# A change to a kernel

A Trainium2 kernel in raw Bass. Each change is traced through the code before it is run; then its result is given, and at the end why.

## The inputs

From the reference program:

~~~python
kernel_name = 'mk_xattn_ffn_d2_seqx_r8_94c3e8'
~~~

The reference program's inputs, by name, type and shape:

~~~text
x: float32 [2, 512, 128]
ctx_1024: float32 [2, 77, 128]
fside_Bx16_0: float32 [2, 16]
L0_xattn_ln1_w: float32 [128]
L0_xattn_ln1_b: float32 [128]
L0_xattn_ln2_w: float32 [128]
L0_xattn_ln2_b: float32 [128]
L0_xattn_Wq: float32 [128, 1024]
L0_xattn_Wkv: float32 [128, 2048]
L0_xattn_Wout: float32 [1024, 128]
L0_ffn_Ws: float32 [128, 8]
L0_ffn_bs: float32 [8]
L0_ffn_W1: float32 [8, 128, 512]
L0_ffn_b1: float32 [8, 512]
L0_ffn_W2: float32 [8, 512, 128]
L0_ffn_b2: float32 [8, 128]
L1_xattn_Wq: float32 [128, 128]
L1_xattn_bq: float32 [128]
L1_xattn_Wk: float32 [128, 128]
L1_xattn_bk: float32 [128]
L1_xattn_Wv: float32 [128, 128]
L1_xattn_bv: float32 [128]
L1_ffn_router_weight: float32 [32, 128]
L1_ffn_router_bias: float32 [32]
L1_ffn_gate_w: float32 [32, 64, 128]
L1_ffn_up_w: float32 [32, 64, 128]
L1_ffn_down_w: float32 [32, 128, 64]
L1_ffn_shared_gate_w: float32 [128, 128]
L1_ffn_shared_up_w: float32 [128, 128]
L1_ffn_shared_down_w: float32 [128, 128]
~~~

## The kernel

This version passes the check below. Parts that the changes do not touch are left out, as marked.

~~~python
from contextlib import ExitStack
import concourse.bass as bass
from concourse import mybir
ALU = mybir.AluOpType
ACT = mybir.ActivationFunctionType
X = mybir.AxisListType.X
F32 = mybir.dt.float32
BF16 = mybir.dt.bfloat16
I32 = mybir.dt.int32
F32R = mybir.dt.float32r
P = 128
B = 2
T = 8
TB = T // B
N = T * P
J = 77
BJ = B * J
H, DH = 16, 64
PAIRS = H // 2
JM, JR = 64, J - 64
RG = 8 * JR
NC = PAIRS + 2
HB = [6, 6, 4]
E0, F0 = 8, 512
FC = F0 // P
# ... lines 26 to 28 left out
E1, I1 = 32, 64
NG, GE = 4, 8
CH = E1 * I1 // P
CHS = CH + 1
LEAD = 6
NHU, NHW = LEAD + 2, 3
EPS = 1e-5
def block_kernel(nc, x, ctx, ctx_t, cols, f_pair, f_head, row, w_kv, wq_t, w_out, w1, w2, b2, l1w, gate, up, down,
                 out):
    es = ExitStack()
    with es:
        def sb(name, shape, dt=F32):
            return es.enter_context(nc.sbuf_tensor(name, shape, dt))
        def sem(name):
            return es.enter_context(nc.semaphore(name))
        ps = es.enter_context(nc.psum_tensor("ps", [P, 8, 512], F32))
        def bank(b, a=0, n=512, p=P):
            return ps[0:p, b, a:a + n]
        def bank16(b):
            return ps[:, b, :].bitcast(BF16)
        xs = sb("xs", [P, T, P])
        z = sb("z", [P, T, P])
        zT = sb("zT", [P, N])
        st = sb("st", [P, T, 6])
# ... lines 53 to 60 stand in the diff
        ones16 = sb("ones16", [P, P], BF16)
        ones_row = sb("ones_row", [1, P])
        tri16 = sb("tri16", [P, P], BF16)
# ... lines 64 to 67 left out
        esel = sb("esel", [3 * E1, CH * P], BF16)
        earlier = sb("earlier", [P, NG, NG])
# ... lines 70 to 72 left out
        cl = sb("cl", [P, 6 + E0 * FC])
        fp = sb("fp", [2, 2 * PAIRS])
        fh = sb("fh", [H, B])
        rw = sb("rw", [P, E0 + P + E1])
        bs_b, bv_b, rb_b = rw[:, 0:E0], rw[:, E0:E0 + P], rw[:, E0 + P:E0 + P + E1]
        wk = sb("wk", [P, H * DH])
        wv = sb("wv", [P, H * DH])
        wqT = sb("wqT", [P, PAIRS, P])
# ... lines 81 to 88 stand in the diff
        def part_of(at, size, pattern, dt=F32, **dims):
            return region[:, at:at + size].bitcast(dt).rearrange(pattern, **dims)
        stc = sb("stc", [J, B, 6])
        mvc = sb("mvc", [J, B, 2])
        rstdc = sb("rstdc", [J, B])
        zc = sb("zc", [J, B, P])
        xnT = sb("xnT", [P, BJ])
        scl = sb("scl", [P, PAIRS, B])
# ... lines 97 to 105 stand in the diff
        pe_ = part_of(0, 2 * H * J, "p (s h j) -> p s h j", s=2, h=H)
        pn = part_of(2 * H * J, 2 * H * J, "p (s k) -> p s k", s=2)
        pT = part_of(4 * H * J, 2 * NC * P, "p (s c q) -> p s c q", s=2, c=NC)
# ... lines 109 to 124 left out
        S = part_of(0, T * E0 * P // 2, "p (t e s) -> p t e s", BF16, t=T, e=E0)
# ... lines 126 to 152 left out
        wp = sb("wp", [P, TB, 3, E1], BF16)
        wT = sb("wT", [3 * E1, N], BF16)
        W = TB * P
        first = ExitStack()
# ... lines 157 to 177 stand in the diff
        consts_ready = sem("consts_ready")
        moe_consts_ready = sem("moe_consts_ready")
        dve_step = sem("dve_step")
# ... lines 181 to 183 left out
        ln_stats = sem("ln_stats")
        ln_rstd = sem("ln_rstd")
# ... lines 186 to 192 left out
        kT_ready = sem("kT_ready")
        v_done = sem("v_done")
        vmain_ready = sem("vmain_ready")
        vrem_ready = sem("vrem_ready")
        vzero = sem("vzero")
        wks_ready = sem("wks_ready")
        ks_done = sem("ks_done")
        ks_read = sem("ks_read")
        crp_ready = sem("crp_ready")
        crow_ready = sem("crow_ready")
        zT_done = sem("zT_done")
        zT_ready = sem("zT_ready")
        m_done = sem("m_done")
        m_even = sem("m_even")
        m_odd = sem("m_odd")
        u_done = sem("u_done")
        u_main = sem("u_main")
        u_rem = sem("u_rem")
        s_done = sem("s_done")
        sub_done = sem("sub_done")
# ... lines 213 to 217 left out
        pv_done = sem("pv_done")
# ... lines 219 to 241 left out
        h_done = sem("h_done")
        hg_ready = sem("hg_ready")
        y_done = sem("y_done")
# ... lines 245 to 250 stand in the diff
        s1_done = sem("s1_done")
        p1s_ready = sem("p1s_ready")
        p1_ready = sem("p1_ready")
# ... lines 254 to 272 left out
        stored = sem("stored")
        block = es.enter_context(nc.Block())
        @block.sync
# ... lines 276 to 298 stand in the diff
                  .then_inc(stored, 16)
            sp.wait_ge(stored, 16 * B)
        @block.gpsimd
        def _(pool):
            steps = [0]
            def link(ins):
                steps[0] += 1
                ins.then_inc(pool_step, 1)
                pool.wait_ge(pool_step, steps[0])
            g = nc.gpsimd
            link(g.memset(ident[:], 0.0))
            link(g.affine_select(out=ident[:], in_=ident[:], compare_op=ALU.not_equal, fill=1.0, base=0,
                                 pattern=[[-1, P]], channel_multiplier=1))
            link(g.memset(pair_sel[:], 1.0))
            link(g.affine_select(out=pair_sel[:], in_=pair_sel[:], compare_op=ALU.is_ge, fill=0.0, base=0,
                                 pattern=[[1, P]], channel_multiplier=-DH))
# ... lines 315 to 338 stand in the diff
            g.iota(slot_no[:], [[1, P]], base=1, channel_multiplier=0, allow_small_or_imprecise_dtypes=True)
            g.iota(digit_i[:], [[1, NM]], base=1, channel_multiplier=0)
            link(g.memset(earlier[:], 1.0))
            g.affine_select(out=earlier[:], in_=earlier[:], compare_op=ALU.is_gt, fill=0.0, base=0,
# ... lines 343 to 356 stand in the diff
                pool.wait_ge(exp_done, 2 * i + 2)
                if i >= 2:
                    pool.wait_ge(t_done, 3 * (i - 1))
                for j0, nj, at in ((0, JM, 0), (JM, JR, H * JM)):
                    ins = g.tensor_tensor(pn[:, s, at:at + H * nj].rearrange("p (h j) -> p h j", h=H),
# ... lines 362 to 368 stand in the diff
                link(g.tensor_copy(zp[:, part], src[:]))
                link(g.tensor_tensor(zr[:], src[:], zp[:, part], ALU.subtract))
            g.tensor_copy(zp[:, 2], zr[:]).then_inc(zp_ready, 1)
            pool.wait_ge(pr_ready, 1)
            for part in range(2):
                src = pr[:] if part == 0 else prr[:, 0]
                link(g.tensor_copy(prp[:, :, :, part], src))
                link(g.tensor_tensor(prr[:, 0], src, prp[:, :, :, part], ALU.subtract))
            g.tensor_copy(prp[:, :, :, 2], prr[:, 0]).then_inc(prp_ready, 1)
            for whole, hi, lo, name in ((gs, gate_hi, gate_lo, "gate"), (us, up_hi, up_lo, "up")):
# ... lines 379 to 387 stand in the diff
                g.tensor_tensor(z_lo[:, r], zT[:, r], z_hi[:, r].bitcast(F32), ALU.subtract).then_inc(zlo_ready, 1)
        @block.scalar
# ... lines 390 to 423 stand in the diff
                a.activation(pe_[:, s, 0:12, :], pe_[:, s, 0:12, :], ACT.Exp).then_inc(exp_done, 1)
                act.wait_ge(sub_done, 2 * i + 2)
                a.activation(pe_[:, s, 12:16, :], pe_[:, s, 12:16, :], ACT.Exp).then_inc(exp_done, 1)
            def evac(i):
                s = i % 2
                if i >= 2:
                    act.wait_ge(pv_done, i - 1)
                for k in range(3):
                    act.wait_ge(t_done, 3 * i + k + 1)
                    if k < 2:
                        a.activation(pT[:, s, 4 * k:4 * k + 4, :], bank(3 + k).rearrange("p (c q) -> p c q", c=4),
                                     ACT.Copy).then_inc(pT_ready, 1)
                    else:
# ... lines 437 to 452 stand in the diff
                act.wait_ge(st_done, t + 1)
                a.activation(ST[:, t].rearrange("p e s -> p (e s)"), bank16(3 + t % 2), ACT.Copy)\
                 .then_inc(ST_ready, 1)
            act.wait_ge(gather_done, 1)
            for half in range(2):
                a.activation(xin[:, 4 * half:4 * half + 4, :], bank(half).rearrange("p (e s) -> p e s", e=4),
                             ACT.Copy).then_inc(xin_ready, 1)
            for e in range(E0):
# ... lines 461 to 463 left out
                for f in range(FC):
                    ins = a.activation(hg[:, e % 2, f, :], bank(5 + e % 2, P * f, P), ACT.Gelu_apprx_tanh,
                                       bias=cl[:, 6 + FC * e + f:7 + FC * e + f])
# ... lines 467 to 472 left out
            for b in range(B):
                act.wait_ge(p1T_done, b + 1)
                a.activation(p1T[:, b], bank(3 + 3 * b, 0, TB * P, J), ACT.Copy).then_inc(p1T_ready, 1)
            for b in range(B):
                zcopy(b, 3)
                a.activation(z_hi[:, 512 * b:512 * b + 512], bank(b), ACT.Copy).then_inc(zhi_ready, 1)
# ... lines 479 to 494 left out
        def _(pe):
            mm = nc.tensor.matmul
            tr = nc.tensor.transpose
            pe.wait_ge(consts_ready, 1)
            pe.wait_ge(ld["fp"], 16)
            mm(bank(7, 0, 16), pair_sel[:], fp[:], start=True, stop=True).then_inc(fexp_done, 1)
# ... lines 501 to 506 left out
            pe.wait_ge(ld["wk"], 16)
            for k in range(3):
                for c in range(3 * k, min(3 * k + 3, PAIRS)):
                    ins = mm(bank(k, BJ * (c - 3 * k), BJ), wk[:, P * c:P * c + P], xnT[:], start=True, stop=True)
# ... lines 511 to 574 stand in the diff
            def turn(i):
                s = i % 2
                pe.wait_ge(nrm_done, i + 1)
                if i == 0:
                    pe.wait_ge(u_main, 4)
                    pe.wait_ge(u_rem, 1)
                else:
                    pe.wait_ge(pT_ready, 3 * i)
                for k in range(3):
                    for c in range(4 * k, min(4 * k + 4, NC)):
                        if c < PAIRS:
                            ins = tr(bank(3 + k, P * (c % 4), P), pn[:, s, P * c:P * c + P], ident[:])
                        else:
                            q = c - PAIRS
                            ins = tr(bank(5, P * q, P, RG), pn[:, s, H * JM + RG * q:H * JM + RG * q + RG], ident[:])
                    ins.then_inc(t_done, 1)
            def attend(i):
                s, b = i % 2, i // TB
                if i >= 2:
                    pe.wait_ge(x1_ready, i - 1)
                for c in range(NC):
                    if c % 4 == 0:
                        pe.wait_ge(pT_ready, 3 * i + c // 4 + 1)
# ... lines 598 to 609 stand in the diff
            for b in range(B):
                ins = mm(bank(4, P * b, P, J), cT[:, J * b:J * b + J], l1vT, start=True, stop=True)
            ins.then_inc(l1v_done, 1)
# ... lines 613 to 620 stand in the diff
            ins.then_inc(lg_done, 1)
            for k in range(SEARCH):
# ... lines 623 to 629 left out
            for k in range(T - 1):
                for w in range(2):
                    mm(rank[:, w, k + 1:T, :], ones16[:],
                       ge[:, w, k, :].unsqueeze(1).broadcast_to([P, T - 1 - k, E0]),
                       start=False, stop=(k == T - 2), skip_group_check=True)
            for t in range(T):
                ins = mm(bank(7, 64, E0), ones16[:], ge[:, 0, t, :], start=(t == 0), stop=(t == T - 1))
# ... lines 637 to 642 stand in the diff
                    for part in range(3):
                        ins = mm(bank(half), zp[:, part, t, :],
                                 S[:, t, 4 * half:4 * half + 4, :].rearrange("p e s -> p (e s)"),
                                 start=(t == 0 and part == 0), stop=(t == T - 1 and part == 2))
# ... lines 647 to 656 left out
            def expert_h(e):
                if e == 0:
                    pe.wait_ge(ld["w1"], 16)
# ... lines 660 to 665 left out
            def expert_y(e):
                if e == 0:
                    pe.wait_ge(ld["w2"], 16)
# ... lines 669 to 698 left out
            for b in range(B):
                pe.wait_ge(zT_ready, 5 + b)
# ... lines 701 to 710 left out
            for b in range(B):
                pe.wait_ge(p1T_ready, b + 1)
                for t in range(TB):
                    ins = mm(bank(5 + 2 * b, P * t, P), p1T[:, b, P * t:P * t + P], v1[:, b, :], start=True, stop=True)
                ins.then_inc(pv1_done, 1)
            for b in range(B):
                trans_half(b, b, 3 * T + 4 * b + 4)
# ... lines 718 to 724 stand in the diff
                for t in range(TB):
                    q = TB * b + t
                    ins = mm(bank(7, E1 * q, E1), zT[:, P * q:P * q + P], rwT, start=True, stop=True)
# ... lines 728 to 761 left out
            def down_mm(n):
                b, c = divmod(n, CHS)
                if c < CH:
                    pe.wait_ge(hw_ready, CH * b + c + 1)
# ... lines 766 to 771 left out
                mm(bank(6), dn[:, P * c:P * c + P], rhs, start=(c == 0), stop=(c == CH)).then_inc(dn_done, 1)
# ... lines 773 to 793 left out
        def _(dve):
            v = nc.vector
            steps = [0]
            def link(ins):
                steps[0] += 1
                ins.then_inc(dve_step, 1)
                dve.wait_ge(dve_step, steps[0])
            def stats(t0, t1):
                for t in range(t0, t1):
                    ins = v.bn_stats(st[:, t, :], xs[:, t, :])
                link(ins)
                for t in range(t0, t1):
                    ins = v.bn_aggr(mv[:, t, :], st[:, t, :])
                return ins
            def norm(t0, t1, r):
                for t in range(t0, t1):
                    v.tensor_scalar(z[:, t, :], xs[:, t, :], mv[:, t, 0:1], r[:, t:t + 1], ALU.subtract, ALU.mult)\
                     .then_inc(z_ready, 1)
            dve.wait_ge(ld["ctx"], 16)
# ... lines 813 to 819 left out
            dve.wait_ge(ctx_stats, 1)
            for b in range(B):
# ... lines 822 to 845 stand in the diff
                c0, c1_ = 3 * k, min(3 * k + 3, PAIRS)
# ... lines 847 to 859 stand in the diff
                    for c in range(2):
                        pp = (2 * k + c) % 4
# ... lines 862 to 877 stand in the diff
                    return ps[:, 0:2, 0:6 * J].rearrange("p k (h j) -> p k h j", j=J)
                return ps[:, 2:3, 0:4 * J].rearrange("p k (h j) -> p k h j", j=J)
            def submax(i):
                s = i % 2
                for g, (a, b) in enumerate(SG):
                    dve.wait_ge(s_done, 2 * i + g + 1)
# ... lines 884 to 888 left out
                    v.tensor_tensor(pe_[:, s, a:b, :].rearrange("p (k h) j -> p k h j", k=k), sbank(g),
                                    mx1[:, s, a:b].rearrange("p (k h) -> p k h", k=k).unsqueeze(3)
                                    .broadcast_to([P, k, h, J]), ALU.subtract).then_inc(sub_done, 1)
            def sums(i):
                s = i % 2
                dve.wait_ge(exp_done, 2 * i + 2)
                link(v.tensor_reduce(sm1[:, s, :], pe_[:, s], X, ALU.add))
                v.reciprocal(rc1[:, s, :], sm1[:, s, :]).then_inc(rc_ready, 1)
            def resid(i):
                dve.wait_ge(pv_done, i + 1)
# ... lines 899 to 917 stand in the diff
            dve.wait_ge(ld["row"], 16)
            v.tensor_tensor(v1[:], bank(4, 0, 2 * P, J).rearrange("p (b d) -> p b d", b=B),
                            bv_b[0:J].unsqueeze(1).broadcast_to([J, B, P]), ALU.add).then_inc(l1v_ready, 1)
# ... lines 921 to 928 stand in the diff
            link(ins)
            link(v.memset(best[:], 0.0))
            dve.wait_ge(lg_done, 1)
            bt = lambda a: a.unsqueeze(2).broadcast_to([P, T, E0])
# ... lines 933 to 935 left out
            v.tensor_tensor(lg[:], lg[:], bt(sm8[:, 0, :]), ALU.subtract).then_inc(lgs_ready, 1)
# ... lines 937 to 939 left out
            v.tensor_tensor(pr[:], lg[:], bt(sm8[:, 2, :]), ALU.mult).then_inc(pr_ready, 1)
# ... lines 941 to 975 left out
            dve.wait_ge(ld["b2"], 16)
            for e in range(E0):
# ... lines 978 to 986 left out
                v.tensor_tensor(yp[:, s, 2], y3[:], yp[:, s, 1], ALU.subtract).then_inc(yp_ready, 1)
            for b in range(B):
                dve.wait_ge(sc_done, 2 * (E0 - 1) + b + 1)
                link(v.tensor_tensor(xs[:, TB * b:TB * b + TB, :], xs[:, TB * b:TB * b + TB, :],
                                     bank(3 + b).rearrange("p (t d) -> p t d", t=TB), ALU.add))
# ... lines 992 to 998 stand in the diff
                dve.wait_ge(s1_done, b + 1)
                s1 = bank(2 + 2 * b, 0, TB * J).rearrange("p (t j) -> p t j", t=TB)
                link(v.tensor_reduce(sm4[:, b, 0, :], s1, X, ALU.max))
                v.tensor_tensor(p1[:, b], s1, sm4[:, b, 0, :].unsqueeze(2).broadcast_to([P, TB, J]), ALU.subtract)\
# ... lines 1003 to 1007 left out
            for b in range(B):
                dve.wait_ge(pv1_done, b + 1)
                for t in range(TB):
                    q = TB * b + t
                    ins = v.scalar_tensor_tensor(out=xs[:, q, :], in0=bank(5 + 2 * b, P * t, P),
                                                 scalar=sm4[:, b, 2, t:t + 1], in1=xs[:, q, :], op0=ALU.mult,
                                                 op1=ALU.add)
                ins.then_inc(x3_ready, 1)
# ... lines 1016 to 1022 stand in the diff
                dve.wait_ge(sig_ready, b + 1)
                link(v.tensor_tensor(sf[:], sc[:, b], rb_b.unsqueeze(1).broadcast_to([P, TB, E1]), ALU.add))
# ... lines 1025 to 1065 left out
            def route_weights(b):
# ... lines 1067 to 1078 left out
                v.tensor_tensor(wp[:, :, 2, :], r1[:], wp[:, :, 1, :], ALU.subtract).then_inc(wp_ready, 1)
            def mul_up(n):
# ... lines 1081 to 1084 left out
                v.tensor_tensor(hu[:, n % NHU, :], sg[:, n % 2, :], bank(2 + n % 2), ALU.mult).then_inc(hu_ready, 1)
            def mul_w(n):
# ... lines 1087 to 1094 left out
                v.tensor_tensor(hw[:, m % NHW, :], hu[:, n % NHU, :], bank(4 + m % 2), ALU.mult).then_inc(hw_ready, 1)
            def add_out(b):
                dve.wait_ge(yt_done, b + 1)
                v.tensor_tensor(xs[:, TB * b:TB * b + TB, :], xs[:, TB * b:TB * b + TB, :],
                                bank(7).rearrange("p (t d) -> p t d", t=TB), ALU.add).then_inc(yo_ready, 1)
# ... lines 1100 to 1103 left out
            for n in range(len(ROUTE), B * CHS + LEAD):
                if n >= LEAD:
                    mul_w(n - LEAD)
                    if n - LEAD == CH:
                        dve.wait_ge(dn_done, CHS)
# ... lines 1109 to 1115 left out
            dve.wait_ge(dn_done, B * CHS)
# ... lines 1117 to 1158 left out
~~~

## The check

Each version is built for the chip and then run in the instruction-level simulator with its race detector on. The run must end, and the outputs must be finite and agree with the reference within bounds. A version can fail by a data race, a semaphore race, a deadlock, NaN or inf, wrong values, a read of memory that it has not written, or a refusal by the build. The simulator fills memory that was never written with NaN and refuses most reads of bytes that still belong to an earlier tile.

## Change 1, to the kernel above

~~~diff
--- before.py
+++ after.py
@@ -53,8 +53,6 @@
         mv = sb("mv", [P, T, 2])
         veps = sb("veps", [P, T])
         rstd = sb("rstd", [P, T])
-        rsq = sb("rsq", [P, T])
-        rstd2 = sb("rstd2", [P, T])
         neghalf = sb("neghalf", [P, T])
         ident = sb("ident", [P, P])
         ident16 = sb("ident16", [P, P], BF16)
@@ -81,8 +79,6 @@
         lw = sb("lw", [P, 3 * P + E1 + E0])
         l1q, l1kT, l1vT, rwT = lw[:, 0:P], lw[:, P:2 * P], lw[:, 2 * P:3 * P], lw[:, 3 * P:3 * P + E1]
         rwS = lw[:, 3 * P + E1:3 * P + E1 + E0]
-        w1s = sb("w1s", [P, E0, F0])
-        w2s = sb("w2s", [P, E0, FC, P])
         b2s = sb("b2s", [P, E0, P])
         dn = sb("dn", [P, CHS * P])
         region = sb("region", [P, 2 * T * E0 * P // 2])
@@ -97,9 +93,7 @@
         wks = sb("wks", [P, H])
         cr = sb("cr", [H, 3, B, J])
         crp = sb("crp", [H, 3, B, J], BF16)
-        crow = sb("crow", [3, B, H, J], BF16)
-        vmain = part_of(0, PAIRS * B * P, "p (c b k) -> p c b k", c=PAIRS, b=B)
-        vrem = part_of(PAIRS * B * P, 2 * B * 5 * RG, "p (q b k) -> p q b k", q=2, b=B)
+        crow = sb("crow", [3, H, B, J], BF16)
         mx1 = sb("mx1", [P, 2, H])
         sm1 = sb("sm1", [P, 2, H])
         rc1 = sb("rc1", [P, 2, H])
@@ -157,21 +151,29 @@
         with first:
             gs = first.enter_context(nc.sbuf_tensor("gs", [P, CHS * P], F32))
             us = first.enter_context(nc.sbuf_tensor("us", [P, CHS * P], F32))
+            vmain = gs[:, 0:PAIRS * B * P].rearrange("p (c b k) -> p c b k", c=PAIRS, b=B)
+            vrem = us[:, 0:2 * B * 5 * RG].rearrange("p (q b k) -> p q b k", q=2, b=B)
             M = first.enter_context(nc.sbuf_tensor("M", [P, B, H, J], F32))
             U = first.enter_context(nc.sbuf_tensor("U", [P, B, NC, P], F32))
             kT = first.enter_context(nc.sbuf_tensor("kT", [P, PAIRS, B, J], F32))
             wo = first.enter_context(nc.sbuf_tensor("wo", [P, PAIRS, P], F32))
+            M_hi = first.enter_context(nc.sbuf_tensor("M_hi", [P, B, H, J], F32R))
+            M_lo = first.enter_context(nc.sbuf_tensor("M_lo", [P, B, H, J], F32R))
+            zq_hi = first.enter_context(nc.sbuf_tensor("zq_hi", [P, N], F32R))
+            zq_lo = first.enter_context(nc.sbuf_tensor("zq_lo", [P, N], F32R))
         gate_lo = sb("gate_lo", [P, CHS * P], F32R)
         up_lo = sb("up_lo", [P, CHS * P], F32R)
         gate_hi = sb("gate_hi", [P, CHS * P], F32R)
         up_hi = sb("up_hi", [P, CHS * P], F32R)
         z_hi = sb("z_hi", [P, N], F32R)
         z_lo = sb("z_lo", [P, N], F32R)
-        spare = sb("spare", [P, B * H * J + B * NC * P + BJ * PAIRS + PAIRS * P - 2 * CHS * P - 2 * N])
+        w1s = sb("w1s", [P, E0, F0])
+        w2s = sb("w2s", [P, E0, FC, P])
         hu = part_of(0, NHU * W, "p (s q) -> p s q", s=NHU)
         hw = part_of(NHU * W, NHW * W, "p (s q) -> p s q", s=NHW)
         sg = part_of((NHU + NHW) * W, 2 * W, "p (s q) -> p s q", s=2)
         yT = region[:, (NHU + NHW + 2) * W:(NHU + NHW + 3) * W]
+        UB = [7, 3, 4, 6]
         ld = {k: sem("ld_" + k) for k in ("x", "ctx", "ctx_t", "cols", "fp", "fh", "row", "wk", "wv", "wq", "wo",
                                           "l1w", "w1", "w2", "b2", "gate", "up", "down")}
         pool_step = sem("pool_step")
@@ -245,6 +247,12 @@
         yp_ready = sem("yp_ready")
         sc_done = sem("sc_done")
         gate_split = sem("gate_split")
+        mhi_ready = sem("mhi_ready")
+        mlo_ready = sem("mlo_ready")
+        zqhi_ready = sem("zqhi_ready")
+        zqlo_ready = sem("zqlo_ready")
+        ident16_ready = sem("ident16_ready")
+        esel_ready = sem("esel_ready")
         zhi_ready = sem("zhi_ready")
         zlo_ready = sem("zlo_ready")
         x2_ready = sem("x2_ready")
@@ -276,23 +284,25 @@
         def _(sp):
             sp.dma_start(c_nat[:], ctx.rearrange("b j d -> j b d")).then_inc(ld["ctx"], 16)
             sp.dma_start(cl[:], cols).then_inc(ld["cols"], 16)
-            sp.dma_start(fp[:], f_pair).then_inc(ld["fp"], 16)
-            sp.dma_start(xs[:], x).then_inc(ld["x"], 16)
             sp.dma_start(wqT[:], wq_t.rearrange("(c p) d -> p c d", p=P)).then_inc(ld["wq"], 16)
+            sp.dma_start(wv[:], w_kv[:, H * DH:2 * H * DH]).then_inc(ld["wv"], 16)
             sp.dma_start(fh[:], f_head).then_inc(ld["fh"], 16)
+            sp.dma_start(wo[:], w_out.rearrange("(c p) d -> p c d", p=P)).then_inc(ld["wo"], 16)
+            sp.dma_start(rw[:], row.broadcast_to([P, E0 + P + E1])).then_inc(ld["row"], 16)
+            sp.wait_ge(crp_ready, 1)
+            for part in range(3):
+                sp.dma_start(crow[part:part + 1, :, :, :], crp[:, part, :, :]).then_inc(crow_ready, 16)
             sp.dma_start(cT[:], ctx_t).then_inc(ld["ctx_t"], 16)
             sp.dma_start(lw[:], l1w).then_inc(ld["l1w"], 16)
-            sp.wait_ge(crp_ready, 1)
-            for part in range(3):
-                for b in range(B):
-                    sp.dma_start(crow[part:part + 1, b, :, :], crp[:, part, b, :]).then_inc(crow_ready, 16)
-            sp.dma_start(rw[:], row.broadcast_to([P, E0 + P + E1])).then_inc(ld["row"], 16)
-            sp.dma_start(w1s[:], w1.rearrange("p (e f) -> p e f", e=E0)).then_inc(ld["w1"], 16)
-            sp.dma_start(w2s[:], w2.rearrange("p (e c d) -> p e c d", e=E0, c=FC)).then_inc(ld["w2"], 16)
             sp.dma_start(b2s[:].rearrange("p e d -> p (e d)"), b2.broadcast_to([P, E0 * P])).then_inc(ld["b2"], 16)
+            sp.wait_ge(u_done, 5)
             sp.dma_start(gs[:], gate).then_inc(ld["gate"], 16)
             sp.dma_start(us[:], up).then_inc(ld["up"], 16)
             sp.dma_start(dn[:], down).then_inc(ld["down"], 16)
+            sp.wait_ge(s_done, 2 * T)
+            sp.wait_ge(pv_done, T)
+            sp.dma_start(w1s[:], w1.rearrange("p (e f) -> p e f", e=E0)).then_inc(ld["w1"], 16)
+            sp.dma_start(w2s[:], w2.rearrange("p (e c d) -> p e c d", e=E0, c=FC)).then_inc(ld["w2"], 16)
             for b in range(B):
                 sp.wait_ge(yo_ready, b + 1)
                 sp.dma_start(out[b].rearrange("(t p) d -> p t d", p=P), xs[:, TB * b:TB * b + TB, :])\
@@ -315,24 +325,25 @@
             link(g.affine_select(out=pair_sel[:], in_=pair_sel[:], compare_op=ALU.is_ge, fill=0.0, base=DH - 1,
                                  pattern=[[-1, P]], channel_multiplier=DH))
             link(g.memset(neghalf[:], -0.5))
-            g.tensor_copy(ident16[:], ident[:])
             g.memset(ones_row[:], 1.0)
             g.memset(ones16[:], 1.0).then_inc(consts_ready, 1)
             pool.wait_ge(ctx_stats, 1)
             link(g.tensor_scalar(rstdc[:], mvc[:, :, 1], EPS, None, ALU.add))
             g.tensor_tensor(rstdc[:], rstdc[:], neghalf[0:J, 0:B], ALU.pow).then_inc(ctx_rstd, 1)
             g.memset(vmain, 0.0)
+            g.memset(vrem, 0.0).then_inc(vzero, 1)
             def ln(a, b, count):
                 pool.wait_ge(ln_stats, count)
                 link(g.tensor_scalar(veps[:, a:b], mv[:, a:b, 1], EPS, None, ALU.add))
                 return g.tensor_tensor(rstd[:, a:b], veps[:, a:b], neghalf[:, a:b], ALU.pow)
-            link(ln(0, T, 1))
-            link(g.tensor_tensor(rsq[:], rstd[:], rstd[:], ALU.mult))
-            link(g.tensor_tensor(rsq[:], rsq[:], mv[:, :, 1], ALU.mult))
-            link(g.tensor_scalar(rsq[:], rsq[:], EPS, None, ALU.add))
-            link(g.tensor_tensor(rstd2[:], rsq[:], neghalf[:], ALU.pow))
-            g.tensor_tensor(rstd[:], rstd[:], rstd2[:], ALU.mult).then_inc(ln_rstd, 1)
-            g.memset(vrem, 0.0).then_inc(vzero, 1)
+            pool.wait_ge(ln_stats, 1)
+            link(g.tensor_scalar(veps[:], mv[:, :, 1], 1.0 + EPS, EPS * EPS, ALU.mult, ALU.add))
+            g.tensor_tensor(rstd[:], veps[:], neghalf[:], ALU.pow).then_inc(ln_rstd, 1)
+            pool.wait_ge(ks_read, 1)
+            for part in range(2):
+                link(g.tensor_copy(crp[:, part], cr[:, part]))
+                link(g.tensor_tensor(cr[:, part + 1], cr[:, part], crp[:, part], ALU.subtract))
+            g.tensor_copy(crp[:, 2], cr[:, 2]).then_inc(crp_ready, 1)
             link(g.memset(tri16[:], 1.0))
             g.affine_select(out=tri16[:], in_=tri16[:], compare_op=ALU.is_ge, fill=0.0, base=0,
                             pattern=[[1, P]], channel_multiplier=-1)
@@ -343,14 +354,15 @@
                             pattern=[[1, NG], [-1, NG]], channel_multiplier=0)
             link(g.memset(scan_keep[:], 1.0))
             link(g.memset(scan_keep[:, :, 0:1], 0.0))
-            link(g.memset(esel[:], 1.0))
-            for part in range(3):
-                e = esel[part * E1:(part + 1) * E1, :]
-                link(g.affine_select(out=e, in_=e, compare_op=ALU.is_ge, fill=0.0, base=0,
-                                     pattern=[[1, CH * P]], channel_multiplier=-I1))
-                link(g.affine_select(out=e, in_=e, compare_op=ALU.is_ge, fill=0.0, base=I1 - 1,
-                                     pattern=[[-1, CH * P]], channel_multiplier=I1))
-            g.memset(veps[:], 0.0).then_inc(moe_consts_ready, 1)
+            g.memset(esel[0:1, 0:1], 1.0).then_inc(moe_consts_ready, 1)
+            pool.wait_ge(pool_step, steps[0])
+            def low_parts(b):
+                pool.wait_ge(mhi_ready, b + 1)
+                g.tensor_tensor(M_lo[:, b], M[:, b], M_hi[:, b].bitcast(F32), ALU.subtract).then_inc(mlo_ready, 1)
+                pool.wait_ge(zqhi_ready, b + 1)
+                r = slice(512 * b, 512 * b + 512)
+                g.tensor_tensor(zq_lo[:, r], zT[:, r], zq_hi[:, r].bitcast(F32), ALU.subtract).then_inc(zqlo_ready, 1)
+            low_parts(0)
             for i in range(T):
                 s = i % 2
                 pool.wait_ge(rc_ready, i + 1)
@@ -362,7 +374,11 @@
                                           pe_[:, s, :, j0:j0 + nj],
                                           rc1[:, s].unsqueeze(2).broadcast_to([P, H, nj]), ALU.mult)
                 ins.then_inc(nrm_done, 1)
-            ln(0, T, 2).then_inc(ln_rstd, 1)
+                if i == 1:
+                    low_parts(1)
+                if i == T - 2:
+                    ln(0, TB, 2).then_inc(ln_rstd, 1)
+            ln(TB, T, 3).then_inc(ln_rstd, 1)
             pool.wait_ge(z_ready, 2 * T)
             for part in range(2):
                 src = z if part == 0 else zr
@@ -379,9 +395,17 @@
                 pool.wait_ge(ld[name], 16)
                 link(g.tensor_copy(hi[:], whole[:]))
                 g.tensor_tensor(lo[:], whole[:], hi[:].bitcast(F32), ALU.subtract).then_inc(gate_split, 1)
+            link(g.memset(esel[:], 1.0))
+            for part in range(3):
+                e = esel[part * E1:(part + 1) * E1, :]
+                link(g.affine_select(out=e, in_=e, compare_op=ALU.is_ge, fill=0.0, base=0,
+                                     pattern=[[1, CH * P]], channel_multiplier=-I1))
+                ins = g.affine_select(out=e, in_=e, compare_op=ALU.is_ge, fill=0.0, base=I1 - 1,
+                                      pattern=[[-1, CH * P]], channel_multiplier=I1)
+            ins.then_inc(esel_ready, 1)
             for k in range(2):
                 for b in range(B):
-                    ln(TB * b, TB * b + TB, 3 + 2 * k + b).then_inc(ln_rstd, 1)
+                    ln(TB * b, TB * b + TB, 4 + 2 * k + b).then_inc(ln_rstd, 1)
             for b in range(B):
                 pool.wait_ge(zhi_ready, b + 1)
                 r = slice(512 * b, 512 * b + 512)
@@ -390,34 +414,44 @@
         def _(act):
             a = nc.scalar
             act.dma_start(wk[:], w_kv[:, 0:H * DH]).then_inc(ld["wk"], 16)
-            act.dma_start(wv[:], w_kv[:, H * DH:2 * H * DH]).then_inc(ld["wv"], 16)
-            act.dma_start(wo[:], w_out.rearrange("(c p) d -> p c d", p=P)).then_inc(ld["wo"], 16)
+            act.dma_start(xs[:], x).then_inc(ld["x"], 16)
+            act.dma_start(fp[:], f_pair).then_inc(ld["fp"], 16)
+            act.wait_ge(consts_ready, 1)
+            a.activation(ident16[:], ident[:], ACT.Copy).then_inc(ident16_ready, 1)
+            for k in range(3):
+                act.wait_ge(m_done, 2 * k + 1)
+                nh = min(3, 8 - 3 * k)
+                for b in range(B):
+                    src = bank(3 + k, 0, nh * BJ).rearrange("p (h b j) -> p h b j", h=nh, b=B)
+                    ins = a.activation(M[:, b, 6 * k:6 * k + 2 * nh:2, :], src[:, :, b, :], ACT.Copy)
+                ins.then_inc(m_even, 1)
+            act.wait_ge(ld["cols"], 16)
+            for half in range(2):
+                act.wait_ge(zT_done, half + 1)
+                a.activation(zT[:, 512 * half:512 * half + 512], bank(7 if half == 0 else 2), ACT.Identity,
+                             bias=cl[:, 3:4], scale=cl[:, 2:3]).then_inc(zT_ready, 1)
+            def high_parts(b):
+                if b == 0:
+                    act.wait_ge(m_even, 3)
+                    act.wait_ge(m_odd, 3)
+                    act.wait_ge(zT_ready, 2)
+                a.activation(M_hi[:, b], M[:, b], ACT.Copy).then_inc(mhi_ready, 1)
+                a.activation(zq_hi[:, 512 * b:512 * b + 512], zT[:, 512 * b:512 * b + 512], ACT.Copy)\
+                 .then_inc(zqhi_ready, 1)
+            high_parts(0)
             act.wait_ge(vzero, 1)
             for k in range(4):
-                act.wait_ge(v_done, k + 1)
+                act.wait_ge(vrem_ready, k + 1)
                 for h2 in range(2):
                     r = slice(DH * h2, DH * h2 + DH)
                     src = ps[r, 3 + k, 0:2 * BJ].rearrange("p (c b j) -> p c b j", c=2, b=B)
                     ins = a.activation(vmain[r, 2 * k:2 * k + 2, :, JM * h2:JM * h2 + JM], src[:, :, :, 0:JM], ACT.Copy)
                 ins.then_inc(vmain_ready, 1)
-            act.wait_ge(ld["cols"], 16)
-            for half in range(2):
-                act.wait_ge(zT_done, half + 1)
-                a.activation(zT[:, 512 * half:512 * half + 512], bank(7), ACT.Identity, bias=cl[:, 3:4],
-                             scale=cl[:, 2:3]).then_inc(zT_ready, 1)
-            for k in range(3):
-                act.wait_ge(m_done, 2 * k + 1)
-                nh = min(3, 8 - 3 * k)
-                for b in range(B):
-                    src = bank(k, 0, nh * BJ).rearrange("p (h b j) -> p h b j", h=nh, b=B)
-                    ins = a.activation(M[:, b, 6 * k:6 * k + 2 * nh:2, :], src[:, :, b, :], ACT.Copy)
-                ins.then_inc(m_even, 1)
-            for b in range(B):
-                for half in range(2):
-                    act.wait_ge(u_done, 2 * b + half + 1)
-                    a.activation(U[:, b, 4 * half:4 * half + 4, :],
-                                 bank([6, 7, 3, 4][2 * b + half]).rearrange("p (c d) -> p c d", c=4), ACT.Copy)\
-                     .then_inc(u_main, 1)
+            def u_copy(k):
+                b, half = divmod(k, 2)
+                act.wait_ge(u_done, k + 1)
+                a.activation(U[:, b, 4 * half:4 * half + 4, :],
+                             bank(UB[k]).rearrange("p (c d) -> p c d", c=4), ACT.Copy).then_inc(u_main, 1)
             def exps(i):
                 s = i % 2
                 act.wait_ge(sub_done, 2 * i + 1)
@@ -437,16 +471,22 @@
                         a.activation(pT[0:RG, s, 8:10, :],
                                      bank(5, 0, 256, RG).rearrange("p (c q) -> p c q", c=2),
                                      ACT.Copy).then_inc(pT_ready, 1)
-            for i in range(T + 2):
-                if i >= 2:
-                    evac(i - 2)
-                if i < T:
-                    exps(i)
             def zcopy(half, k):
                 act.wait_ge(zT_done, 2 * k + half + 1)
                 a.activation(zT[:, 512 * half:512 * half + 512], bank(half), ACT.Copy).then_inc(zT_ready, 1)
-            for half in range(2):
-                zcopy(half, 1)
+            u_copy(0)
+            exps(0)
+            for k in range(1, 4):
+                u_copy(k)
+            exps(1)
+            high_parts(1)
+            for i in range(2, T + 2):
+                if i == T + 1:
+                    zcopy(0, 1)
+                evac(i - 2)
+                if i < T:
+                    exps(i)
+            zcopy(1, 1)
             act.wait_ge(lgs_ready, 1)
             a.activation(lg[:], lg[:], ACT.Exp).then_inc(lge_ready, 1)
             for t in range(T):
@@ -511,64 +551,74 @@
                 ins.then_inc(k_done, 1)
             pe.wait_ge(wks_ready, 1)
             mm(bank(7, 0, BJ, H), wks[:], xnT[:], start=True, stop=True).then_inc(ks_done, 1)
-            pe.wait_ge(ld["wv"], 16)
-            for k in range(4):
-                for c in range(2 * k, 2 * k + 2):
-                    ins = mm(bank(3 + k, BJ * (c - 2 * k), BJ), wv[:, P * c:P * c + P], xnT[:], start=True, stop=True)
-                ins.then_inc(v_done, 1)
             def trans_half(half, b, count):
                 pe.wait_ge(z_ready, count)
                 for t in range(4):
                     ins = tr(bank(b, P * t, P), z[:, 4 * half + t, :], ident[:])
                 ins.then_inc(zT_done, 1)
-            pe.wait_ge(ks_read, 1)
-            trans_half(0, 7, 4)
-            pe.wait_ge(zT_ready, 1)
-            trans_half(1, 7, 8)
-            pe.wait_ge(kT_ready, 3)
             pe.wait_ge(ld["wq"], 16)
             for k in range(3):
+                pe.wait_ge(kT_ready, k + 1)
                 for h2 in range(2):
-                    if h2 == 1:
-                        pe.wait_ge(vmain_ready, k + 1)
-                        pe.wait_ge(vrem_ready, k + 1)
                     r = slice(DH * h2, DH * h2 + DH)
                     for c in range(3 * k, min(3 * k + 3, PAIRS)):
-                        ins = mm(bank(3 * h2 + k, BJ * (c - 3 * k), BJ), wqT[r, c, :],
+                        ins = mm(bank(3 + k if h2 == 0 else [6, 0, 1][k], BJ * (c - 3 * k), BJ), wqT[r, c, :],
                                  kT[r, c].rearrange("p b j -> p (b j)"), start=True, stop=True)
                     ins.then_inc(m_done, 1)
-            pe.wait_ge(ld["wo"], 16)
-            pe.wait_ge(vmain_ready, 4)
-            pe.wait_ge(vrem_ready, 4)
-            pe.wait_ge(zT_ready, 2)
-            for b in range(B):
-                for half in range(2):
-                    if b == 1:
-                        pe.wait_ge(m_odd, half + 1)
+                if k == 1:
+                    pe.wait_ge(ks_read, 1)
+                    trans_half(0, 7, 4)
+            trans_half(1, 2, 8)
+            pe.wait_ge(ld["wv"], 16)
+            for k in range(4):
+                if k < 3:
+                    pe.wait_ge(m_even, k + 1)
+                else:
+                    pe.wait_ge(m_odd, 1)
+                for c in range(2 * k, 2 * k + 2):
+                    ins = mm(bank(3 + k, BJ * (c - 2 * k), BJ), wv[:, P * c:P * c + P], xnT[:], start=True, stop=True)
+                ins.then_inc(v_done, 1)
+            def u_mains():
+                pe.wait_ge(ld["wo"], 16)
+                pe.wait_ge(vmain_ready, 4)
+                pe.wait_ge(vrem_ready, 4)
+                for k in range(4):
+                    b, half = divmod(k, 2)
                     for c in range(4):
                         p = 4 * half + c
-                        ins = mm(bank([6, 7, 3, 4][2 * b + half], P * c, P), vmain[:, p, b, :], wo[:, p, :],
-                                 start=True, stop=True)
+                        ins = mm(bank(UB[k], P * c, P), vmain[:, p, b, :], wo[:, p, :], start=True, stop=True)
                     ins.then_inc(u_done, 1)
-            pe.wait_ge(m_odd, 3)
-            for b in range(B):
-                for q in range(2):
-                    for c in range(4):
-                        ins = mm(bank(5, P * (2 * b + q), P, RG), vrem[:, q, b, RG * c:RG * c + RG], wo[:, 4 * q + c, :],
-                                 start=(c == 0), stop=(c == 3))
-            ins.then_inc(u_done, 1)
-            pe.wait_ge(m_even, 3)
-            pe.wait_ge(crow_ready, 16 * 6)
+            def u_rems():
+                for b in range(B):
+                    for q in range(2):
+                        for c in range(4):
+                            ins = mm(bank(5, P * (2 * b + q), P, RG), vrem[:, q, b, RG * c:RG * c + RG],
+                                     wo[:, 4 * q + c, :], start=(c == 0), stop=(c == 3))
+                ins.then_inc(u_done, 1)
             def scores(i):
                 b = i // TB
-                if i > 0:
-                    pe.wait_ge(sub_done, 2 * i)
+                if i == 0:
+                    pe.wait_ge(m_even, 3)
+                    pe.wait_ge(m_odd, 3)
+                    pe.wait_ge(zT_ready, 2)
+                    pe.wait_ge(crow_ready, 16 * 3)
+                if i == 2 or i == TB:
+                    pe.wait_ge(mlo_ready, b + 1)
+                    pe.wait_ge(zqlo_ready, b + 1)
                 h0 = 0
                 for k, nh in enumerate(HB):
-                    mm(bank(k, 0, nh * J), zT[:, P * i:P * i + P], M[:, b, h0:h0 + nh, :].rearrange("p h j -> p (h j)"),
-                       start=True, stop=False)
-                    ins = mm(bank(k, 0, nh * J), ones16[0:3, :],
-                             crow[:, b, h0:h0 + nh, :].rearrange("p h j -> p (h j)"), start=False, stop=True)
+                    if i > 0 and k != 1:
+                        pe.wait_ge(sub_done, 2 * i - 1 if k == 0 else 2 * i)
+                    cols = lambda m: m[:, b, h0:h0 + nh, :].rearrange("p h j -> p (h j)")
+                    r = slice(P * i, P * i + P)
+                    if i < 2:
+                        mm(bank(k, 0, nh * J), zT[:, r], cols(M), start=True, stop=False)
+                    else:
+                        mm(bank(k, 0, nh * J), zq_hi[:, r], cols(M_hi), start=True, stop=False)
+                        mm(bank(k, 0, nh * J), zq_hi[:, r], cols(M_lo), start=False, stop=False)
+                        mm(bank(k, 0, nh * J), zq_lo[:, r], cols(M_hi), start=False, stop=False)
+                    ins = mm(bank(k, 0, nh * J).rearrange("p (h j) -> p h j", h=nh), ones16[0:3, :],
+                             crow[:, h0:h0 + nh, b, :], start=False, stop=True)
                     if k >= 1:
                         ins.then_inc(s_done, 1)
                     h0 += nh
@@ -598,12 +648,18 @@
                     r = P if c < PAIRS else RG
                     ins = mm(bank(6 + s, 0, P), pT[0:r, s, c, :], U[0:r, b, c, :], start=(c == 0), stop=(c == NC - 1))
                 ins.then_inc(pv_done, 1)
-            for i in range(T + 2):
+            scores(0)
+            u_mains()
+            scores(1)
+            u_rems()
+            for i in range(2, T + 2):
                 if i < T:
                     scores(i)
-                if i >= 2:
-                    turn(i - 2)
-                    attend(i - 2)
+                if i == T + 1:
+                    pe.wait_ge(sub_done, 2 * T)
+                    trans_half(0, 0, T + 4)
+                turn(i - 2)
+                attend(i - 2)
             pe.wait_ge(ld["l1w"], 16)
             pe.wait_ge(ld["ctx_t"], 16)
             mm(bank(3, 0, BJ), l1kT, cT[:], start=True, stop=True).then_inc(l1k_done, 1)
@@ -613,8 +669,7 @@
             pe.wait_ge(l1k_ready, 1)
             mm(bank(5, 0, BJ), l1q, k1T[:], start=True, stop=True)
             mm(bank(5, 256, BJ, 1), cl[:, 4:5], k1T[:], start=True, stop=True).then_inc(l1m_done, 1)
-            for half in range(2):
-                trans_half(half, half, T + 4 * half + 4)
+            trans_half(1, 1, T + 8)
             pe.wait_ge(zT_ready, 4)
             for t in range(T):
                 ins = mm(bank(2, E0 * t, E0), zT[:, P * t:P * t + P], rwS, start=True, stop=True)
@@ -637,6 +692,7 @@
             ins.then_inc(rank_done, 1)
             pe.wait_ge(zp_ready, 1)
             pe.wait_ge(prp_ready, 1)
+            pe.wait_ge(ident16_ready, 1)
             for t in range(T):
                 pe.wait_ge(S_ready, t + 1)
                 for half in range(2):
@@ -718,7 +774,7 @@
             pe.wait_ge(zT_ready, 8)
             pe.wait_ge(gate_split, 2)
             pe.wait_ge(ld["down"], 16)
-            pe.wait_ge(moe_consts_ready, 1)
+            pe.wait_ge(esel_ready, 1)
             for b in range(B):
                 if b == 1:
                     pe.wait_ge(sig_ready, 1)
@@ -822,24 +878,16 @@
                 ins = v.tensor_scalar(zc[:, b, :], c_nat[:, b, :], mvc[:, b, 0:1], rstdc[:, b:b + 1], ALU.subtract,
                                       ALU.mult)
             ins.then_inc(zc_ready, 1)
+            dve.wait_ge(ld["x"], 16)
+            stats(0, T).then_inc(ln_stats, 1)
             dve.wait_ge(fexp_done, 1)
             v.tensor_scalar(scl[:], bank(7, 0, 16).rearrange("p (c b) -> p c b", b=B), 1.0, DH ** -0.5, ALU.add,
                             ALU.mult).then_inc(scl_ready, 1)
             dve.wait_ge(ld["cols"], 16)
             dve.wait_ge(zcT_done, 1)
             v.tensor_scalar(xnT[:], bank(7, 64, BJ), cl[:, 0:1], cl[:, 1:2], ALU.mult, ALU.add).then_inc(xnT_ready, 1)
-            dve.wait_ge(ld["x"], 16)
-            stats(0, T).then_inc(ln_stats, 1)
             dve.wait_ge(ld["wk"], 16)
             v.tensor_reduce(wks[:], wk[:].rearrange("p (h d) -> p h d", h=H), X, ALU.add).then_inc(wks_ready, 1)
-            dve.wait_ge(ks_done, 1)
-            dve.wait_ge(ld["fh"], 16)
-            for b in range(B):
-                ins = v.tensor_scalar(cr[:, 0, b, :], bank(7, J * b, J, H), fh[:, b:b + 1], DH ** -0.5, ALU.mult,
-                                      ALU.mult)
-            ins.then_inc(ks_read, 1)
-            dve.wait_ge(ln_rstd, 1)
-            norm(0, T, rstd)
             dve.wait_ge(scl_ready, 1)
             for k in range(3):
                 dve.wait_ge(k_done, k + 1)
@@ -847,13 +895,26 @@
                 v.tensor_tensor(kT[:, c0:c1_], bank(k, 0, BJ * (c1_ - c0)).rearrange("p (c b j) -> p c b j", b=B, j=J),
                                 scl[:, c0:c1_, :].unsqueeze(3).broadcast_to([P, c1_ - c0, B, J]), ALU.mult)\
                  .then_inc(kT_ready, 1)
-            dve.wait_ge(ks_read, 1)
-            for part in range(2):
-                link(v.tensor_copy(crp[:, part], cr[:, part]))
-                link(v.tensor_tensor(cr[:, part + 1], cr[:, part], crp[:, part], ALU.subtract))
-            v.tensor_copy(crp[:, 2], cr[:, 2]).then_inc(crp_ready, 1)
+                if k == 1:
+                    dve.wait_ge(ln_rstd, 1)
+                    norm(0, TB, rstd)
+            dve.wait_ge(ks_done, 1)
+            dve.wait_ge(ld["fh"], 16)
+            for b in range(B):
+                ins = v.tensor_scalar(cr[:, 0, b, :], bank(7, J * b, J, H), fh[:, b:b + 1], DH ** -0.5, ALU.mult,
+                                      ALU.mult)
+            ins.then_inc(ks_read, 1)
+            norm(TB, T, rstd)
+            for k in range(3):
+                dve.wait_ge(m_done, 2 * k + 2)
+                nh = min(3, 8 - 3 * k)
+                for b in range(B):
+                    src = bank([6, 0, 1][k], 0, nh * BJ).rearrange("p (h b j) -> p h b j", h=nh, b=B)
+                    ins = v.tensor_copy(M[:, b, 6 * k + 1:6 * k + 2 * nh:2, :], src[:, :, b, :])
+                ins.then_inc(m_odd, 1)
+            dve.wait_ge(vzero, 1)
             for k in range(4):
-                dve.wait_ge(vmain_ready, k + 1)
+                dve.wait_ge(v_done, k + 1)
                 for h2 in range(2):
                     r = slice(DH * h2, DH * h2 + DH)
                     src = ps[r, 3 + k, 0:2 * BJ].rearrange("p (c b j) -> p c b j", c=2, b=B)
@@ -862,16 +923,6 @@
                         at = RG * pp + 2 * JR * pp + JR * h2
                         ins = v.tensor_copy(vrem[r, k // 2, :, at:at + JR], src[:, c, :, JM:J])
                 ins.then_inc(vrem_ready, 1)
-            for k in range(3):
-                dve.wait_ge(m_done, 2 * k + 2)
-                nh = min(3, 8 - 3 * k)
-                for b in range(B):
-                    src = bank(3 + k, 0, nh * BJ).rearrange("p (h b j) -> p h b j", h=nh, b=B)
-                    ins = v.tensor_copy(M[:, b, 6 * k + 1:6 * k + 2 * nh:2, :], src[:, :, b, :])
-                ins.then_inc(m_odd, 1)
-            dve.wait_ge(u_done, 5)
-            v.tensor_copy(U[0:RG, :, 8:10, :], bank(5, 0, 512, RG).rearrange("p (b q d) -> p b q d", b=B, q=2))\
-             .then_inc(u_rem, 1)
             SG = [(0, 12), (12, 16)]
             def sbank(g):
                 if g == 0:
@@ -899,19 +950,33 @@
                 v.tensor_tensor(xs[:, i, :], xs[:, i, :], bank(6 + i % 2, 0, P), ALU.add).then_inc(x1_ready, 1)
                 if i > 0:
                     dve.wait_ge(x1_ready, i)
-                    v.bn_stats(st[:, i - 1, :], xs[:, i - 1, :])
+                    ins = v.bn_stats(st[:, i - 1, :], xs[:, i - 1, :])
+                    if i == TB:
+                        link(ins)
+            def aggregate(t0, t1):
+                for t in range(t0, t1):
+                    ins = v.bn_aggr(mv[:, t, :], st[:, t, :])
+                ins.then_inc(ln_stats, 1)
             for i in range(T + 3):
                 if 1 <= i <= T:
                     sums(i - 1)
                 if i < T:
                     submax(i)
+                if i == 1:
+                    dve.wait_ge(u_done, 5)
+                    v.tensor_copy(U[0:RG, :, 8:10, :], bank(5, 0, 512, RG).rearrange("p (b q d) -> p b q d", b=B, q=2))\
+                     .then_inc(u_rem, 1)
                 if i >= 3:
                     resid(i - 3)
+                if i == TB + 3:
+                    aggregate(0, TB)
+                if i == T:
+                    dve.wait_ge(ln_rstd, 2)
+                    dve.wait_ge(ln_stats, 2)
+                    norm(0, TB, rstd)
             dve.wait_ge(x1_ready, T)
             link(v.bn_stats(st[:, T - 1, :], xs[:, T - 1, :]))
-            for t in range(T):
-                ins = v.bn_aggr(mv[:, t, :], st[:, t, :])
-            ins.then_inc(ln_stats, 1)
+            aggregate(TB, T)
             dve.wait_ge(l1k_done, 1)
             v.tensor_scalar(k1T[:], bank(3, 0, BJ), cl[:, 5:6], None, ALU.add).then_inc(l1k_ready, 1)
             dve.wait_ge(l1v_done, 1)
@@ -921,8 +986,8 @@
             dve.wait_ge(l1m_done, 1)
             v.tensor_copy(c1[:], bank(5, 256, BJ, 1))
             v.tensor_copy(M1[:], bank(5, 0, BJ)).then_inc(l1m_ready, 1)
-            dve.wait_ge(ln_rstd, 2)
-            norm(0, T, rstd)
+            dve.wait_ge(ln_rstd, 3)
+            norm(TB, T, rstd)
             dve.wait_ge(moe_consts_ready, 1)
             for k in range(SEARCH):
                 ins = v.tensor_scalar(digits[:, k, :], digit_i[:], 3 * (SEARCH - 1 - k), None, ALU.logical_shift_left)
@@ -992,7 +1057,7 @@
                 stats(TB * b, TB * b + TB).then_inc(ln_stats, 1)
             v.memset(sm4[:], 0.0).then_inc(x2_ready, 1)
             for b in range(B):
-                dve.wait_ge(ln_rstd, 3 + b)
+                dve.wait_ge(ln_rstd, 4 + b)
                 norm(TB * b, TB * b + TB, rstd)
             dve.wait_ge(x2_ready, 1)
             for b in range(B):
@@ -1016,7 +1081,7 @@
                 dve.wait_ge(x3_ready, b + 1)
                 stats(TB * b, TB * b + TB).then_inc(ln_stats, 1)
             for b in range(B):
-                dve.wait_ge(ln_rstd, 5 + b)
+                dve.wait_ge(ln_rstd, 6 + b)
                 norm(TB * b, TB * b + TB, rstd)
             by_group = sf[:].rearrange("p t (g k) -> p (t g) k", g=NG)
             def route_groups(b):
~~~

### Trace

1. Hunks in order.
- `rsq`, `rstd2` go; `w1s`, `w2s` move below the `first` block; `spare` goes.
- `crow` becomes [3, H, B, J]; `vmain`, `vrem` move from `region` into `gs`, `us`.
- `first` gains `M_hi`, `M_lo`, `zq_hi`, `zq_lo` (F32R); `UB = [7, 3, 4, 6]`; six new semaphores.
- Sync: loads reordered, 3 `crow` DMAs, new waits on `u_done`, `s_done`, `pv_done`.
- Pool: `ident16` copy leaves, one-step `rstd`, `crp` split arrives, `esel` build moves late, a one-element `esel` memset signals `moe_consts_ready`, `low_parts`, split `ln`.
- Scalar: loads of `xs`, `fp`; `ident16` copy; M from banks 3 to 5; zT from banks 7, 2; `high_parts`; `u_copy`.
- Tensor: M to banks 3+k and [6,0,1]; V later; three-term scores; early `trans_half(0, 0, T + 4)`.
- Vector: reordering, `aggregate`, `ln_rstd` counts raised by one.

2. SBUF aliasing, in 4-byte words per partition. `CH` = 16, `CHS * P` = 2176. `first`: `gs` 0..2176, `us` ..4352, `M` (2464) ..6816, `U` (2560) ..9376, `kT` (1232) ..10608, `wo` (1024) ..11632, `M_hi` ..14096, `M_lo` ..16560, `zq_hi` ..17584, `zq_lo` ..18608. After it: four 2176 tensors end at 8704, `z_hi`, `z_lo` end at 10752, `w1s` ..14848, `w2s` ..18944. The old layout held 11632 + 8192 = 19824, so space shrinks. Do the `w1s`/`w2s` loads overwrite live data? They cover `wo`, `M_hi`, `M_lo`, `zq_hi`, `zq_lo`. `sp.wait_ge(s_done, 2 * T)` follows the last score matmul, matmuls complete in program order, and `wo` was last read in `u_rems`, before `u_done` 5. Closed.

3. `gs`/`us` loads over `vmain`/`vrem`. `vmain` needs 2048 words and `vrem` 2·2·5·104 = 2080, both under 2176. The last readers are `u_mains` (`u_done` 1..4) and `u_rems` (5); `sp.wait_ge(u_done, 5)` precedes both DMAs. The memsets and copies precede those matmuls through `vzero`, `vmain_ready` 4, `vrem_ready` 4.

4. Banks before attention.
- M k=0 writes banks 3, 6 after `kT_ready` 1. k=1 writes 4 and 0 after `kT_ready` 2; k=2 writes 5 and 1 after `kT_ready` 3, so the K results in banks 0, 1 are already read. The two row tiles h2=0, 1 use different banks.
- `trans_half(0, 7, 4)` waits `ks_read` 1 and `z_ready` 4. Vector reaches `norm(0, TB)` at k=1, then needs `k_done` 3 and `ks_done`, both issued earlier on Tensor. No cycle.
- `trans_half(1, 2, 8)` writes bank 2 after `kT_ready` 3.
- V banks 3..5 wait `m_even` k+1, bank 6 waits `m_odd` 1. Vector reads each V bank first, Scalar follows `vrem_ready` k+1, so one reader at a time.
- `scores(0)` waits `m_odd` 3 and `zT_ready` 2, freeing banks 0, 1, 2.
- `u_mains` writes 7, 3, 4, 6 after both V copies; `u_rems` writes 5. `turn(0)` waits `u_main` 4 and `u_rem` 1 before banks 3..7 are reused.

5. Score loop. `scores(1)`: k=0 waits `sub_done` 1 (banks 0, 1 read), k=2 waits 2 (bank 2 read). `scores(7)`: 13, 14. `scores(2)` waits `mlo_ready` 1, `zqlo_ready` 1; `scores(4)` waits 2. `low_parts(1)` sits after normalisation i=1 and needs `high_parts(1)`, which follows `exps(1)` and waits on nothing further. `u_copy(1..3)` needs only `u_mains`. Vector at i=1 waits `u_done` 5, which follows `scores(1)`, needing `submax(0)` only. The chain resolves.

6. Split layer norm. `ln_stats`: 1 at the start, 2 from `aggregate(0, TB)` at i=7, 3 from `aggregate(TB, T)`, then 4+. Pool `ln(0, TB, 2)` sits after normalisation i=6. Vector i=7 runs `resid(4)`, needing `attend(4)` and `nrm_done` 5, already given. Vector i=8 waits `ln_rstd` 2 after `sums(7)`; Pool supplies it before normalisation 7. The `link(ins)` at `i == TB` covers the last `bn_stats` before `bn_aggr`. `zcopy(0, 1)` overwrites `zT` after `zT_done` 3, which follows `scores(7)` and the wait of `scores(4)` on `zqlo_ready` 2. `trans_half(0, 0, 12)` waits `sub_done` 16. No deadlock here.

7. `crow`. Each DMA reads `crp[:, part]` as (h, b, j) and writes `crow[part]` as (h, b, j); 3 × 16 matches `crow_ready, 16 * 3`, the full total. Pool reads `cr` after `ks_read` 1, with links between dependent steps.

8. The two writes of `esel[0, 0]` on Pool. New line: `g.memset(esel[0:1, 0:1], 1.0).then_inc(moe_consts_ready, 1)`. The next line, `pool.wait_ge(pool_step, steps[0])`, names a count already met by the previous `link`, and this memset does not increment `pool_step`. Later `link(g.memset(esel[:], 1.0))` writes the same byte. Is there an order between them? Pool never waits on `moe_consts_ready`, but Vector does: `dve.wait_ge(moe_consts_ready, 1)` precedes its line `.then_inc(pr_ready, 1)`, and Pool runs `pool.wait_ge(pr_ready, 1)` before the gate split and the `esel` build. That chain closes the suspicion.

9. The moved `esel` loop. Old form: both `affine_select` calls were inside `link(...)`. New form: the second is `ins = g.affine_select(...)` with no link; only part 2 increments `esel_ready`. Within a part, the first select is linked before the second reads `e`. Parts cover partitions 0-31, 32-63, 64-95, disjoint, so part p+1 does not touch what part p wrote. Are the unlinked selects of parts 0 and 1 complete when Tensor passes `esel_ready` 1? The Trainium skill (GPSIMD Engine Reference) warns that consecutive Pool instructions are no barrier between cores, but states that an instruction completes only when all eight cores finish it, and each core takes instructions in turn. The linked first select of the next part therefore completes after each core finished its share of the earlier one. Closed by that link.

10. Removed waits and moved reads. `ident16` is written after `consts_ready` and read after `ident16_ready`; `bank16` transposes follow in Tensor order. The first `veps` write precedes `ln(0, TB, 2)` through `ln_rstd` and `ln_stats`. `stats(0, T)` still follows `ld["x"]`. `high_parts(0)` waits `m_even` 3, `m_odd` 3, `zT_ready` 2, covering both batches. The lines that use `scl_ready` before bank 7 is rewritten are left out.

11. Values. Double norm: r = (v+ε)^-½, r2 = (v/(v+ε)+ε)^-½, product = (v+ε(v+ε))^-½ = (v(1+ε)+ε²)^-½, which matches `1.0 + EPS, EPS * EPS`. The hi·hi + hi·lo + lo·hi sum drops only lo·lo. F32R outputs come from Scalar Copy and Pool subtract, engines with SBUF write ports; moving widths 462 and 308 stay under 512. The Trainium skill does not say more on F32R operand shapes.

12. Weighing. Every bank reuse, alias and semaphore count traced has a closing wait, and no printed line shows a fault. The riskiest new access is the `w1s`/`w2s` load over `M_hi`, `M_lo`, `zq_hi`, `zq_lo` and `wo`, closed by `sp.wait_ge(s_done, 2 * T)`; next come the unlinked `esel` selects, covered by the following link and `esel_ready`. The version is expected to pass, with a race report as the likeliest alternative.

Verdict before the run: it passes the check (chance of passing: 62 in 100).

### Result

The version failed with a data race.

~~~text
RaceCondition: Serialization hazard (Pool instruction with Q7 core 0 reading SBUF partitions 64-79 then Pool instruction with Q7 core 4 reading SBUF partitions 64-79): the earlier instruction is Pool instruction #78 and engine Pool is only synchronized with Pool instructions through #77 when the current instruction issues; two Q7 cores both reading, or both writing, the same 16 SBUF partitions at the same time can corrupt data and hang the Pool engine (seen on trn2 hardware). Make the Pool engine wait for the earlier instruction's completion before it issues the current one.
Earlier instruction:
I-223 :  PL TensorScalarAffineSelect wait:S[pool_step]>=32 out=[dt.bfloat16@esel_set+131072:[[2048, 32], [1, 2048]]] in=[R[Pool_zero], dt.bfloat16@esel_set+131072:[[2048, 32], [1, 2048]]] base=63 pattern=[[-1, 2048]] channel_multiplier=64 compare_op=AluOpType.is_ge fill_value=nan  update:S[esel_ready]++1
Current instruction:
I-225 :  PL TensorScalarPtr wait:S[ln_stats]>=4 out=[dt.float32@veps_set:[[8, 128], [1, 4]]] in=[dt.float32@mv_set+1:[[16, 128], [2, 4]], 0.00001] op0=AluOpType.add reverse0=False op1=AluOpType.bypass reverse1=False apply_transpose=False is_tensor_scalar_addr=False is_scalar_tensor_tensor=False is_tensor_tensor_scan=False negate_second_output=False  update:S[pool_step]++1
~~~

## Trying a fix

The message names two consecutive Pool instructions. The earlier, #78, is the part 2 `affine_select` with `base=I1 - 1`, which updates `esel_ready`. It starts at partition 64, and cores count from the operand's start, so Q7 core 0 reads 64-79. The current one is the `veps` add of `ln(0, TB, 4)`, waiting `ln_stats` >= 4. It reads `mv` from partition 0, so core 4 reads 64-79. The change replaced `link(...)` on the second select with `ins = g.affine_select(...)`, leaving Pool synchronized only through #77, the linked first select. Step 9 checked `esel` bytes and Tensor, not core ownership. Pool must wait for #78 before `ln`; its existing `esel_ready` increment supplies that. Parts 0 and 1 need nothing more: their successors also use cores 0 and 1, on disjoint partitions.

~~~diff
--- before.py
+++ after.py
@@ -404,4 +404,5 @@
                                       pattern=[[-1, CH * P]], channel_multiplier=I1)
             ins.then_inc(esel_ready, 1)
+            pool.wait_ge(esel_ready, 1)
             for k in range(2):
                 for b in range(B):
~~~

Pool now sees `esel_ready` 1, hence completion of #78, before it issues any `ln` instruction from partition 0. The semaphore rises once and Tensor's wait keeps its count, while #78 depends on nothing after this wait, so no cycle arises. No other printed Pool operand starts above partition 0. The remaining risk is a fault in the later layer norms or the left-out lines that this report hid; their printed counts, 4 to 7, agree. Chance of passing: 84 in 100.

The patched version passed the check.

The pass confirms that Pool's wait on `esel_ready` orders the last select before `ln`; the version was not run on a chip. It cures the fault, gives up only the overlap of that select with the next Pool instruction, and keeps the change. The forecast's "No other printed Pool operand starts above partition 0" is false: the `esel` slices of part 1 start at 32, and part 2's first select also starts at 64.

## Why change 1 failed

The rule comes from the message: two Q7 cores must not both read, or both write, the same 16 SBUF partitions at once, even in different tensors. The Trainium skill (GPSIMD Engine Reference) adds that consecutive Pool instructions are no barrier between cores. Before the change both selects stood inside `link(...)`, which made Pool wait for each. The message reports possible corruption and a Pool hang, seen on trn2 hardware.

The trace in hindsight. Step 9 saw that the link was dropped, but asked only whether the selects of parts 0 and 1 were complete for Tensor, and ended "Closed by that link." It never looked at what Pool issues after part 2, the `tensor_scalar` in `ln(TB * b, TB * b + TB, 4 + 2 * k + b)`.

It also did not ask which cores serve a slice starting at 32 or 64. "Part p+1 does not touch what part p wrote" is true, and disjoint partitions keep the parts apart under the message's rule as well, but it says nothing of the instruction after part 2.

Step 12 repeated the error with "covered by the following link and `esel_ready`": part 2's second select had no following link in the loop, and Pool did not wait on `esel_ready` before the patched version. Its "no printed line shows a fault" was false as well. The word offsets in step 2 and the counts in steps 5 and 6 recount correctly.

To carry over. When a change drops or moves the completion wait after a Pool instruction, check each Pool instruction that is issued before Pool next waits for that one, and count the cores from each operand's start partition. If a different core would read partitions that the earlier instruction reads, or write partitions that it writes, even in another tensor, Pool itself must wait for the earlier one to complete.
